# A change to a kernel

A Trainium2 kernel in raw Bass. Each change is traced through the code before it is run; then its result is given, and at the end why.

## The inputs

From the reference program:

~~~python
kernel_name = 'mk_lm_tower_d1_tok_ids768_r4_295233'
~~~

The reference program's inputs, by name, type and shape:

~~~text
x: int32 [32, 256]
mask_BS_i1_0: int32 [32, 256]
L0_tok_emb_word: float32 [8000, 192]
L0_tok_emb_pos: float32 [1024, 192]
L0_tok_emb_ln_s: float32 [192]
L0_tok_emb_ln_b: float32 [192]
L0_tok_Wq: float32 [4, 192, 192]
L0_tok_bq: float32 [4, 192]
L0_tok_Wk: float32 [4, 192, 192]
L0_tok_bk: float32 [4, 192]
L0_tok_Wv: float32 [4, 192, 192]
L0_tok_bv: float32 [4, 192]
L0_tok_Wo: float32 [4, 192, 192]
L0_tok_bo: float32 [4, 192]
L0_tok_ln1_s: float32 [4, 192]
L0_tok_ln1_b: float32 [4, 192]
L0_tok_W1: float32 [4, 192, 768]
L0_tok_b1: float32 [4, 768]
L0_tok_W2: float32 [4, 768, 192]
L0_tok_b2: float32 [4, 192]
L0_tok_ln2_s: float32 [4, 192]
L0_tok_ln2_b: float32 [4, 192]
L0_attn_W_attn: float32 [192, 576]
L0_attn_b_attn: float32 [576]
L0_attn_W_proj: float32 [192, 192]
L0_attn_b_proj: float32 [192]
L0_ffn_gate_weight: float32 [16, 192]
L0_ffn_Wg: float32 [16, 768, 192]
L0_ffn_Wu: float32 [16, 768, 192]
L0_ffn_Wd: float32 [16, 192, 768]
L0_ffn_Ws_g: float32 [384, 192]
L0_ffn_Ws_u: float32 [384, 192]
L0_ffn_Ws_d: float32 [192, 384]
~~~

## The kernel

This version passes the check below. Parts that the changes do not touch are left out, as marked.

~~~python
import numpy as np
import concourse.bass as bass
from concourse import mybir
from collections import namedtuple
from contextlib import ExitStack
F32 = mybir.dt.float32
BF16 = mybir.dt.bfloat16
I32 = mybir.dt.int32
ALU = mybir.AluOpType
ACT = mybir.ActivationFunctionType
AX = mybir.AxisListType.X
P = 128
D = 192
DC = 96
NH = 12
DH = 16
S = 256
W = 64
T = S // P
FF = 768
FC = FF // P
FS = 384
FSC = FS // P
E = 16
NST = 2
SLOTS = 6
STK = P
D64 = 64
SIG0 = D + D64
XROW = SIG0 + E
# ... lines 31 to 34 left out
ST = (0, 1)
# ... lines 36 to 40 left out
CAUSAL_STACK_LINKS = 7
MAX_LINKS = 2
TOK_BACK_LINKS = 7
# ... lines 44 to 49 stand in the diff
def constants():
    def cols(ranges, fn):
        m = np.zeros((P, SCOLS), np.float32)
# ... lines 53 to 58 left out
    masks = np.stack([
# ... lines 60 to 75 left out
    return {"c_eye": np.eye(P, dtype=np.float32), "c_masks": masks, "c_window": window, "c_rope": rope}
# ... lines 77 to 79 left out
    before = same & (r[:, None] < r[None, :])
# ... lines 81 to 108 left out
class Phase:
# ... lines 110 to 113 left out
    def value(self, key, it, k=None):
        n = self.n[key]
        return it * n + ((n if k is None else k) + (key in self.lifted))
    def wait(self, eng, key, s, it, k=None):
        assert k != 0 or key in self.lifted, key
        eng.wait_ge(self.sem[key][s], self.value(key, it, k))
    def wait_apart(self, eng, key, s, it, k, held, held_value):
        wait_apart(eng, self.sem[key][s], self.value(key, it, k), held, held_value)
    def inc(self, ins, key, s):
        ins.then_inc(self.sem[key][s], 16 if key in ("h_in", "am_in", "h_st", "x_st", "y_st", "s_st", "xp", "mr", "mT", "r_in") else 1)
def build(nc, a, out, B, L, V):
    ctx = ExitStack()
    with ctx:
        N = B * S
        NT = N // P
        PAIRS = B // NST
        NIT = L * PAIRS
        CAP = N // E * 2
        hbuf = nc.dram_tensor("hbuf", [(L + 1) * N + NST * S, D], F32, kind="Internal").ap()
# ... lines 133 to 140 left out
def embed(nc, a, hbuf, am_d, B, V, HROWS):
    N = B * S
    NT = N // P
    G = 4
# ... lines 145 to 147 left out
    with ExitStack() as ctx:
        sb = lambda name, shape, dt: ctx.enter_context(nc.sbuf_tensor("emb_" + name, shape, dt))
# ... lines 150 to 173 left out
        def _(sp):
# ... lines 175 to 181 left out
            for g in range(STEPS):
                sp.wait_ge(z_ok, g + 1)
                rows = hbuf[g * G * P:(g + 1) * G * P, :]
                sp.dma_start(rows.rearrange("(t p) d -> p t d", p=P), z[g % 2][:]).then_inc(z_out[g % 2], 16)
                if g == 0:
                    rows = hbuf[HROWS:HROWS + G * P, :]
                    sp.dma_start(rows.rearrange("(t p) d -> p t d", p=P), z[0][:]).then_inc(z_out[0], 16)
# ... lines 189 to 208 left out
        def _(dve):
# ... lines 210 to 223 left out
            src = 0
            for sh in (1, 2, 4, 8, 16, 32, 64):
# ... lines 226 to 229 left out
                src = 1 - src
# ... lines 231 to 234 left out
            def moments(g):
# ... lines 236 to 245 left out
                nc.vector.tensor_scalar(ve[u][:], mv[u][:, :, 1], 1e-12, None, ALU.add).then_inc(var_ok, 1)
            def normalise(g):
                u, e = g % 2, emb[:, g * G:(g + 1) * G, :]
                for t in range(G):
                    last = nc.vector.scalar_tensor_tensor(e[:, t, :], e[:, t, :], mv[u][:, t, 0:1], lnw[:, 0:D],
                                                          ALU.subtract, ALU.mult)
# ... lines 252 to 255 left out
                for t in range(G):
                    last = nc.vector.scalar_tensor_tensor(z[u][:, t, :], e[:, t, :], rstd[u][:, t:t + 1], lnw[:, D:2 * D],
                                                          ALU.mult, ALU.add)
# ... lines 259 to 264 left out
def tower(nc, a, hbuf, am_d, xs, sd, out, B, L):
    N = B * S
    NT = N // P
    PAIRS = B // NST
    NIT = L * PAIRS
    with ExitStack() as ctx:
        sb = lambda name, shape, dt: ctx.enter_context(nc.sbuf_tensor(name, shape, dt))
        sbs = lambda name, shape, dt: [sb(f"{name}{s}", shape, dt) for s in ST]
        sem = Semaphores(nc)
        banks = [ctx.enter_context(nc.psum_tensor(f"banks{s}", [P, 4, 512], F32)) for s in ST]
        bank = [[banks[s][:, i, :] for i in range(4)] for s in ST]
# ... lines 276 to 282 stand in the diff
        b1 = sb("b1", [P, FC], F32)
        L1S, L1B, B2 = (vec[:, i * D:(i + 1) * D] for i in range(3))
        L2S, L2B = (vec2[:, i * D:(i + 1) * D] for i in range(2))
        eye = sb("eye", [P, P], F32)
# ... lines 287 to 292 left out
        kb = sb("kb", [P, NT + T], F32)
        amc = sb("amc", [P, NT], F32)
        half = sb("half", [P, T], F32)
# ... lines 296 to 301 stand in the diff
        stack = sbs("stack", [P, T, 2, NH, STK], BF16)
        qkT = sbs("qkT", [P, 2 * NH, S], BF16)
        qT = [x[:, 0:NH, :] for x in qkT]
        kT = [x[:, NH:2 * NH, :] for x in qkT]
        oT = sbs("oT", [P, 3 * S], F32)
        mx = sbs("mx", [P, T, NH], F32)
        rows_of = lambda c: slice(0, DC + 1 - c)
        mrow = sbs("mrow", [P, T, P], BF16)
        mrT = sbs("mrT", [P, T, P], BF16)
        NPT = 8
        pT = sbs("pT", [P, NPT, SCOLS], F32)
        amb = sbs("amb", [P, S], F32)
        wam = sbs("wam", [P, T, S], F32)
        den = sbs("den", [P, T, NH], F32)
        att = sbs("att", [P, T, D], F32)
        resid = sbs("resid", [P, T, D], F32)
        resid2 = sbs("resid2", [P, T, D], F32)
        h1 = sbs("h1", [P, T, D], F32)
        hout = sbs("hout", [P, T, D], F32)
        stt = sbs("stt", [P, T, 6], F32)
# ... lines 322 to 328 stand in the diff
        w_qk, w_v, w_back, w_ffn = sem("w_qk"), sem("w_v"), sem("w_back"), sem("w_ffn")
        c_in, c_ok, kb_ok, half_ok = sem("c_in"), sem("c_ok"), sem("kb_ok"), sem("half_ok")
        common = dict(
            h_in=16, r_in=16, hT_ps=1, hT=1, qk_ps=2, v_ps=1, qk=2, v=1, stk=1, xp=32,
            qh=2, sc1=NH, mx=NH // 2, m=1, mr=16, mT=16, sc2=NH, p=NH, pv=NH, ot=1, otT_ps=2, att=1,
            aT_ps=1, aT=1, wo_ps=1, var1=1, rstd1=1, h1=1, h1T_ps=1, h1T=1)
# ... lines 335 to 341 stand in the diff
        flat_pT = lambda s: pT[s][:].rearrange("p a b -> p (a b)")
        def pe_transposes(src, dst):
            for c in range(2):
                for t in range(T):
                    last = nc.tensor.transpose(dst[0:DC, c * S + t * P:c * S + (t + 1) * P],
                                               src[:, t, c * DC:(c + 1) * DC], eye[:])
            return last
        def pe_hidden_T(ph, pe, G, F, causal):
# ... lines 350 to 352 left out
            ph.wait(pe, "x0" if causal else "h_in", s, G.it)
            ph.inc(pe_transposes((h1 if causal else hcur)[s], bank[s][0]), "hT_ps", s)
        def pe_qk(ph, pe, G, F):
            s = G.s
            ph.wait(pe, "hT", s, G.it)
            if F:
                ph.wait(pe, "mx", F.s, F.it)
            if G.wqk is not None:
                pe.wait_ge(w_qk, G.wqk)
            for t in range(T):
                for c in range(2):
                    last = nc.tensor.matmul(bank[s][1 + t][:, 0:2 * D], hTa[s][rows_of(c), c, t * P:(t + 1) * P],
                                            wqk[rows_of(c), c, :], start=(c == 0), stop=(c == 1))
                ph.inc(last, "qk_ps", s)
        def pe_v(ph, pe, V):
            s = V.s
            dst = bank[s][0]
            if V.wv is not None:
# ... lines 371 to 376 left out
        def pe_scores1(ph, pe, F, K, h, masks, qcols, causal):
            s = F.s
            if h == 0:
# ... lines 380 to 388 stand in the diff
            if h >= 4 and h % 2 == 0:
                ph.wait(pe, "mx", s, F.it, h // 2 - 1)
            dst = bank[s][h % 4]
# ... lines 392 to 396 left out
        def pe_scores2(ph, pe, K, V, h, masks, kcols):
            s = K.s
            if h == 1 and V:
                ph.wait(pe, "qk", V.s, V.it)
# ... lines 401 to 404 left out
            dst = bank[s][h % 2]
# ... lines 406 to 408 left out
                                        qT[s][:, h, f0:f0 + w], start=False, stop=(t == T - 1))
            ph.inc(last, "sc2", s)
        def pe_products(ph, pe, K, g, kcols):
# ... lines 412 to 417 stand in the diff
            (_, _, w0), (c1, f1, w1_) = kcols
            parts = [(0, 0, 0, w0), (1, c1, f1, w0 - f1), (1, c1 + w0 - f1, w0, f1 + w1_ - w0)]
            parts = [part for part in parts if part[3]]
            for n, (t, c0, f0, w) in enumerate(parts):
                for j in range(4):
                    last = nc.tensor.matmul(dst[32 * j:32 * j + 32, at + f0:at + f0 + w],
# ... lines 424 to 427 left out
        def pe_unkept(ph, pe, K):
            s = K.s
            ph.wait(pe, "wam", s, K.it)
            ph.wait(pe, "p", s, K.it, NH - 1)
            for t in range(T):
                for k in range(T):
                    last = nc.tensor.matmul(
                        bank[s][0][:, t * D:(t + 1) * D], wam[s][:, k, t * P:(t + 1) * P],
                        vaug[s][:, k, :, 0:DH], start=(k == 0), stop=(k == T - 1))
            ph.inc(last, "u_ps", s)
        def pe_output(ph, pe, K):
            s = K.s
            ph.wait(pe, "ot", s, K.it)
            for t in range(T):
                for g in range(3):
                    last = nc.tensor.transpose(bank[s][1 + t][:, g * P:(g + 1) * P],
                                               oT[s][:, g * S + t * P:g * S + (t + 1) * P], eye[:])
                ph.inc(last, "otT_ps", s)
        def pe_att_T(ph, pe, K):
            ph.wait(pe, "att", K.s, K.it)
            ph.inc(pe_transposes(att[K.s], bank[K.s][3]), "aT_ps", K.s)
        def pe_project(ph, pe, K):
            s = K.s
            ph.wait(pe, "aT", s, K.it)
            if K.wb is not None:
                pe.wait_ge(w_back, K.wb)
            for t in range(T):
                for c in range(2):
                    last = nc.tensor.matmul(bank[s][1][:, t * D:(t + 1) * D], hT[s][rows_of(c), c, t * P:(t + 1) * P],
# ... lines 457 to 526 stand in the diff
        def pe_scores(ph, pe, V, F, K):
            causal = ph is not tok
            qcols, kcols, masks = (CAUSAL_Q, CAUSAL_K, 2) if causal else (BAND_COLS, BAND_COLS, 0)
            for i in range(NH + LEAD):
                if F and i >= LEAD:
                    pe_scores1(ph, pe, F, K, i - LEAD, masks, qcols, causal)
# ... lines 533 to 536 left out
        def tensor_token(ph, pe, G, V, F, K, B):
# ... lines 538 to 546 left out
                pe_att_T(ph, pe, K)
            if V:
                pe_v(ph, pe, V)
# ... lines 550 to 561 stand in the diff
                pe_v(ph, pe, V)
            if G:
                pe_hidden_T(ph, pe, G, F, True)
            if K:
                pe_output(ph, pe, K)
            if G:
# ... lines 568 to 586 stand in the diff
            if K:
                ph.wait(act, "pv", K.s, K.it)
                if not causal:
                    ph.wait(act, "u_ps", K.s, K.it)
            ph.inc(nc.scalar.copy(vaug[s][:, :, :, 0:DH],
                                  bank[s][0][:, 0:2 * D].rearrange("p (t h d) -> p t h d", t=T, h=NH)), "v", s)
        def act_top(ph, act, G):
            s = G.s
            ph.wait(act, "xp", s, G.it, 0)
            for t in range(T):
                ph.wait(act, "qk_ps", s, G.it, t + 1)
                ph.inc(nc.scalar.copy(stack[s][:, t].rearrange("p s h (m d) -> p (s h) m d", d=DH)[:, :, 0, :],
                                      bank[s][1 + t][:, 0:2 * D].rearrange("p (x d) -> p x d", d=DH)), "qh", s)
        def act_qk(ph, act, G):
            s = G.s
            for t in range(T):
                ph.wait(act, "qk_ps", s, G.it, t + 1)
                ph.inc(nc.scalar.copy(qk[s][:, t].rearrange("p s h d -> p (s h d)"), bank[s][1 + t][:, 0:2 * D]), "qk", s)
        def act_probabilities(ph, act, K):
            s = K.s
            for h in range(NH):
# ... lines 608 to 610 left out
                ph.inc(nc.scalar.activation(pT[s][:, h % NPT, :], bank[s][h % 2][:, 0:SCOLS], ACT.Exp, scale=SCALE), "p", s)
            ph.wait(act, "pv", s, K.it, 8)
            nc.scalar.copy(oT[s][:, 0:2 * S], bank[s][2][:])
            ph.wait(act, "pv", s, K.it)
            ph.inc(nc.scalar.copy(oT[s][:, 2 * S:3 * S], bank[s][3][:, 0:S]), "ot", s)
        def act_hidden(ph, act, G):
            ph.wait(act, "hT_ps", G.s, G.it)
            ph.inc(nc.scalar.copy(hTa[G.s][0:DC], bank[G.s][0][0:DC, :]), "hT", G.s)
        def act_att(ph, act, K):
            ph.wait(act, "aT_ps", K.s, K.it)
# ... lines 621 to 627 stand in the diff
            if G:
                act_hidden(ph, act, G)
                act_top(ph, act, G)
# ... lines 631 to 634 left out
            if B:
                s = B.s
                act.wait_ge(w_ffn, B.wf)
# ... lines 638 to 645 stand in the diff
            if K:
                act_probabilities(ph, act, K)
            if V:
# ... lines 649 to 654 left out
            if B:
                s = B.s
                ph.wait(act, "lg_ps", s, B.it)
                ph.inc(nc.scalar.activation(sig[s][:], bank[1 - s][3][:, 0:T * E].rearrange("p (t e) -> p t e", e=E),
# ... lines 659 to 671 stand in the diff
                self.base = turn.it * ph.n[key]
            def link(self, fn):
                if self.k:
                    self.wait()
                self.inc(fn())
            def inc(self, ins):
                self.k += 1
                ins.then_inc(self.ph.sem[self.key][self.s], 1)
            def wait(self):
                self.dve.wait_ge(self.ph.sem[self.key][self.s], self.base + self.k)
# ... lines 682 to 693 left out
        def norm_var(ch, key, eps):
            s = ch.s
            ch.wait()
            ch.ph.inc(nc.vector.tensor_scalar(ve[s][:], mv[s][:, :, 1], eps, None, ALU.add), key, s)
        def norm_scale(ch, it, x, dst, key, done=None, twice=False):
            s = ch.s
            ch.ph.wait(ch.dve, key, s, it)
            for t in range(T):
                last = nc.vector.tensor_scalar(dst[:, t, :], x[:, t, :], mv[s][:, t, 0:1],
                                               rstd[s][:, t:t + 1], ALU.subtract, ALU.mult)
# ... lines 704 to 742 left out
        def dve_stack(ph, dve, ch, F, kbcol, split):
# ... lines 744 to 746 left out
            side = lambda w: stack[s][:, :, w].rearrange("p t h (m d) -> p t h m d", d=DH)
            ph.wait(dve, "qk", s, F.it)
# ... lines 749 to 761 left out
        def dve_row_max(ph, dve, F, p, qcols):
            s = F.s
            ph.wait(dve, "sc1", s, F.it, 2 * p + 2)
            src, at = banks[s][:, 2 * (p % 2):2 * (p % 2) + 2, :], slice(2 * p, 2 * p + 2)
# ... lines 766 to 804 left out
        def dve_add_unkept(ph, dve, ch, K):
            s = K.s
            ch.wait()
            ph.wait(dve, "u_ps", s, K.it)
            ph.inc(nc.vector.tensor_tensor(flat_tok(att[s]), flat_tok(att[s]), bank[s][0][:, 0:2 * D], ALU.add), "att", s)
# ... lines 810 to 816 left out
        def input_norm_end(ph, dve, turn):
            norm_scale(Chain(ph, dve, turn, "nl"), turn.it, hcur[turn.s], h1[turn.s], "rstd0", "x0")
        def vector_token(ph, dve, G, V, F, K, B):
# ... lines 820 to 829 left out
            if K:
                ph.wait(dve, "wo_ps", s, K.it)
                ph.wait(dve, "r_in", s, K.it)
                bc.inc(nc.vector.tensor_tensor(flat_tok(h1[s]), bank[s][1][:, 0:2 * D], flat_tok(resid[s]), ALU.add))
                bc.wait()
                norm_stats(bc, h1[s])
                norm_mean(bc)
                norm_var(bc, "var1", 1e-12)
                dve.wait_ge(w_back, K.wb)
                norm_center(bc, h1[s], L1S)
                norm_finish(bc, K.it, h1[s], "rstd1", L1B, "h1")
# ... lines 841 to 843 left out
            if B:
                b = B.s
                fc = Chain(ph, dve, B, "b2")
# ... lines 847 to 853 stand in the diff
            if B:
                ph.wait(dve, "r2", b, B.it)
                norm_stats(fc, hout[b])
            if V:
                dve_row_max(ph, dve, V, 1, BAND_COLS)
            if B:
                norm_mean(fc)
                norm_var(fc, "var2", 1e-12)
            if V:
                dve_row_max(ph, dve, V, 2, BAND_COLS)
            if B:
                dve.wait_ge(w_ffn, B.wf)
                norm_center(fc, hout[b], L2S)
            if V:
                dve_row_max(ph, dve, V, 3, BAND_COLS)
            if B:
                norm_finish(fc, B.it, hout[b], "rstd2", L2B, "h2")
# ... lines 871 to 873 left out
            if F:
                f = F.s
                ph.wait(dve, "am_in", f, F.it)
                ph.inc(nc.vector.tensor_tensor(wam[f][:], window[:], amb[f][:].unsqueeze(1).to_broadcast([P, T, S]),
                                               ALU.mult), "wam", f)
            if V:
                dve_row_max(ph, dve, V, 5, BAND_COLS)
        def vector_causal(ph, dve, G, V, F, K, B):
# ... lines 882 to 895 left out
            if G:
                sc = Chain(ph, dve, G, "sl")
                ph.wait(dve, "qk", G.s, G.it)
                rotary(nc.vector, sc.link, G.s, 1)
            if K:
                ph.wait(dve, "wo_ps", s, K.it)
                ph.wait(dve, "r_in", s, K.it)
                bc.inc(nc.vector.tensor_tensor(flat_tok(hout[s]), bank[s][1][:, 0:2 * D], flat_tok(resid[s]), ALU.add))
                ph.wait(dve, "x_st", s, K.it, 0)
                bc.wait()
                norm_stats(bc, hout[s])
                norm_mean(bc)
                norm_var(bc, "var1", 1e-5)
                norm_scale(bc, K.it, hout[s], xr[s][:, :, 0:D], "rstd1", "h1", twice=True)
                bc.end()
            if B:
                b = B.s
                gc = Chain(ph, dve, B, "b2")
                ph.wait(dve, "ex", b, B.it)
                gc.inc(nc.vector.tensor_scalar(sig[b][:], sig[b][:], 1.0, None, ALU.add))
                gc.wait()
                ph.inc(nc.vector.reciprocal(xr[b][:, :, SIG0:XROW], sig[b][:]), "sig", b)
                gc.end()
# ... lines 919 to 925 stand in the diff
                dve_stack(ph, dve, sc, G, kb[:, NT:NT + T], True)
# ... lines 927 to 933 stand in the diff
        def pool_rstd(ph, pool, turn, var, done):
            s = turn.s
            ph.wait(pool, var, s, turn.it)
            ph.inc(nc.gpsimd.tensor_tensor(rstd[s][:], ve[s][:], half[:], ALU.pow), done, s)
        def pool_token(ph, pool, G, V, F, K, B):
            if K:
                s = K.s
                pool_rstd(ph, pool, K, "var1", "rstd1")
                pool.wait_ge(w_back, K.wb)
                ph.wait(pool, "h1", s, K.it)
                ph.inc(nc.gpsimd.tensor_tensor(resid2[s][:], h1[s][:], B2.unsqueeze(1).to_broadcast([P, T, D]), ALU.add),
                       "hb2", s)
            if B:
                pool_rstd(ph, pool, B, "var2", "rstd2")
        def pool_causal(ph, pool, G, V, F, K, B):
            if F:
                input_rstd(ph, pool, F.s, F.it + 1)
            if K:
                pool_rstd(ph, pool, K, "var1", "rstd1")
            if G:
                s = G.s
                ph.wait(pool, "qk", s, G.it, 1)
# ... lines 956 to 1007 left out
        def setup_dve(dve):
            dve.wait_ge(c_in, 16 * 6)
            nc.vector.tensor_copy(eyeb[:], eye[:]).then_inc(c_ok, 1)
            nc.vector.tensor_copy(maskb[:], maskf[:]).then_inc(c_ok, 1)
            nc.vector.memset(kb[:, NT:], 0.0).then_inc(c_ok, 1)
            nc.vector.tensor_scalar(kb[:, 0:NT], kb_i[:], 0, -NEG_KEY, ALU.is_gt, ALU.mult).then_inc(kb_ok, 1)
            dve.wait_ge(kb_ok, 1)
            nc.vector.tensor_scalar(kb[:, 0:NT], kb[:, 0:NT], NEG_KEY, None, ALU.add).then_inc(c_ok, 1)
            for s in ST:
                nc.vector.memset(vaug[s][:], 0.0)
                nc.vector.memset(mrow[s][:], 0.0)
                nc.vector.memset(stack[s][:, :, :, :, DC:], 0.0).then_inc(kb_ok, 1)
            dve.wait_ge(kb_ok, 3)
            for s in ST:
                nc.vector.memset(vaug[s][:, :, :, DH:DH + 1], 1.0)
                nc.vector.memset(stack[s][:, :, 0, :, DC:DC + 1], 1.0)
                nc.vector.memset(stack[s][:, :, 1, :, DC + 1:DC + 3], -1.0).then_inc(c_ok, 1)
# ... lines 1025 to 1031 left out
        with nc.Block() as block:
            @block.sync
            def _(sp):
                sp.dma_start(eye[:], a["c_eye"]).then_inc(c_in, 16)
# ... lines 1036 to 1040 left out
                def load_h(it_in, s):
                    rows = hbuf[bass.ds(it_in * (NST * S) + s * S, S), :]
# ... lines 1043 to 1048 left out
                def load_residual(F):
                    s = F.s
                    tok.wait_apart(sp, "h1", s, F.it, 0, c_in, 96)
                    rows = hbuf[bass.ds(F.it * (NST * S) + s * S, S), :]
# ... lines 1053 to 1064 left out
                def load_masks(F):
                    tok.wait_apart(sp, "wam", F.s, F.it, None, c_in, 96)
                    load_am(F.pair + 1, F.s)
                def store(B):
                    s = B.s
                    tok.wait_apart(sp, "h2", s, B.it, None, c_in, 96)
                    rows = hbuf[bass.ds((B.it + PAIRS) * (NST * S) + s * S, S), :]
                    tok.inc(sp.dma_start(rows.rearrange("(t p) d -> p t d", p=P), hout[s][:]), "h_st", s)
                def load_qk(l):
                    sp.dma_start(wqk[:], a["wqkv"][bass.ds(l, 1), :, :, 0:2 * D].rearrange("o p c n -> (o p) c n")).then_inc(w_qk, 16)
                def load_v(l):
                    sp.dma_start(wv[:], a["wqkv"][bass.ds(l, 1), :, :, 2 * D:3 * D].rearrange("o p c n -> (o p) c n")).then_inc(w_v, 16)
                def load_back(l):
                    sp.dma_start(wo[:], a["wo"][bass.ds(l, 1)].rearrange("o p c n -> (o p) c n")).then_inc(w_back, 16)
                    sp.dma_start(vec[:], a["vec"][bass.ds(l, 1), 4 * D:7 * D].to_broadcast([P, 3 * D])).then_inc(w_back, 16)
                def load_ffn(l):
                    for dst, key in ((w1, "w1"), (w2, "w2")):
                        sp.dma_start(dst[:], a[key][bass.ds(l, 1)].rearrange("o p c n -> (o p) c n")).then_inc(w_ffn, 16)
                    sp.dma_start(vec2[:], a["vec"][bass.ds(l, 1), 7 * D:9 * D].to_broadcast([P, 2 * D])).then_inc(w_ffn, 16)
                    sp.dma_start(b1[:], a["b1"][bass.ds(l, 1)].rearrange("o p n -> (o p) n")).then_inc(w_ffn, 16)
# ... lines 1085 to 1096 left out
                def layer(l, last):
# ... lines 1098 to 1105 left out
                    tok.wait_apart(sp, "qk", 1, it + 1, None, c_in, 96)
# ... lines 1107 to 1115 left out
                    tok.wait_apart(sp, "hb2", 1, it + 1, None, c_in, 96)
# ... lines 1117 to 1138 left out
                for s in ST:
# ... lines 1140 to 1142 left out
                    sp.wait_ge(tok.sem["am_in"][s], 16 * (NIT + 1))
# ... lines 1144 to 1159 left out
            @block.tensor
            def _(pe):
                pe.wait_ge(c_ok, 9)
# ... lines 1163 to 1169 stand in the diff
        y_out = out.rearrange("b s d -> (b s) d")
        with nc.Block() as block:
            @block.sync
            def _(sp):
                sp.dma_start(gw[:], a["gw"]).then_inc(c_in, 16)
                def load_h(i, s):
                    rows = hbuf[bass.ds(i * (NST * S) + (L * N + s * S), S), :]
                    car.inc(sp.dma_start(hcur[s][:], rows.rearrange("(t p) d -> p t d", p=P)), "h_in", s)
                def sync_half(ph, sp, G, V, F, K, B):
                    if F:
                        s = F.s
                        ph.wait(sp, "x0", s, F.it)
                        load_h(F.it + 1, s)
                        ph.wait_apart(sp, "h1", s, F.it, 0, c_in, 16 * 7)
                        rows = hbuf[bass.ds(F.it * (NST * S) + (L * N + s * S), S), :]
                        ph.inc(sp.dma_start(resid[s][:], rows.rearrange("(t p) d -> p t d", p=P)), "r_in", s)
                    if V:
# ... lines 1187 to 1193 left out
                        for t in range(T):
                            ph.inc(sp.dma_start_transpose(qkT[s][:, :, t * P:(t + 1) * P],
                                                          stack[s][:, t].rearrange("p w h k -> p (w h k)")), "xp", s)
                    if F:
                        sp_maxima(ph, sp, F, c_in, 16 * 7)
                    if B:
                        s = B.s
                        rows = bass.ds(B.it * (NST * S) + s * S, S)
                        ph.wait(sp, "sig", s, B.it)
                        ph.inc(sp.dma_start(xs[rows, :].rearrange("(t p) d -> p t d", p=P), xr[s][:]), "x_st", s)
                        ph.wait_apart(sp, "sT", s, B.it, None, c_in, 16 * 7)
# ... lines 1205 to 1234 left out
def choose(nc, a, sd, ids_d, N, CAP):
    SEG = P // E
# ... lines 1237 to 1240 left out
    with ExitStack() as ctx:
        sb = lambda name, shape, dt: ctx.enter_context(nc.sbuf_tensor("sel_" + name, shape, dt))
# ... lines 1243 to 1245 left out
        before = sb("before", [P, P], F32)
# ... lines 1247 to 1252 left out
        eye = sb("eye_c", [P, P], F32)
# ... lines 1254 to 1286 left out
        def _(sp):
# ... lines 1288 to 1296 left out
            for u in range(2):
                sp.wait_ge(ids_st[u], 16 * (E // 2) + 1)
        @block.vector
        def _(dve):
# ... lines 1301 to 1306 left out
            with dve.Fori(0, 30) as k:
# ... lines 1308 to 1316 left out
                nc.vector.scalar_tensor_tensor(out=thr[:], in0=cand[:], scalar=flag[:], in1=thr[:],
                                               op0=ALU.mult, op1=ALU.max).then_inc(thr_ok, 1)
# ... lines 1319 to 1326 left out
            nc.vector.tensor_tensor_scan(scan[:], ones[:], eq[:], 0.0, ALU.mult, ALU.add).then_inc(blk_in, 1)
# ... lines 1328 to 1353 left out
            def tables(i):
                for u in range(2):
                    dve.wait_ge(idp_ok[u], i + 1)
                    rows = bass.ds((i * 2 + u) * SEG, SEG)
# ... lines 1358 to 1366 left out
                nc.vector.tensor_tensor(oh_lo[1][:, :, 1, :], oh_lo[1][:, :, 0, :],
                                        tileb[:].unsqueeze(2).to_broadcast([P, NTILE, 32]), ALU.mult).then_inc(oc[1], 1)
                for u in range(2):
# ... lines 1370 to 1373 left out
                    nc.vector.tensor_scalar(oh_lo[u][:, :, 0, :], oh_lo[u][:, :, 0, :], partc[:], None,
                                            ALU.mult).then_inc(oh_ok[u], 1)
            def read_ids(i):
# ... lines 1377 to 1379 left out
                for u in range(2):
                    dve.wait_ge(if_ok[u], i + 1)
                    dve.wait_ge(ids_st[u], i * 16 + 1)
                    nc.vector.scalar_tensor_tensor(out=ids_i[u][:], in0=ps_id[u][0:32, 32:64], scalar=float(P),
                                                   in1=ids_f[u][:], op0=ALU.mult, op1=ALU.add).then_inc(idi_ok[u], 1)
# ... lines 1385 to 1390 left out
        def _(pool):
            with pool.Fori(0, E // 2) as i:
                pool.wait_ge(oc[0], i + 1)
                nc.gpsimd.tensor_tensor(oh_lo[0][:, :, 1, :], oh_lo[0][:, :, 0, :],
                                        tileb[:].unsqueeze(2).to_broadcast([P, NTILE, 32]), ALU.mult).then_inc(by_tile, 1)
# ... lines 1396 to 1430 left out
def experts(nc, a, xs, ids_d, out, N, CAP):
    G = CAP // P
    HALF = 512
    NHALF = CAP // HALF
    y_out = out.rearrange("b s d -> (b s) d")
    U = (0, 1)
    with ExitStack() as ctx:
        sb = lambda name, shape, dt: ctx.enter_context(nc.sbuf_tensor("exp_" + name, shape, dt))
        sem = Semaphores(nc)
        eye = sb("eye_x", [P, P], F32)
# ... lines 1441 to 1447 left out
        sg = [sb(f"sg{u}", [P, HALF], F32) for u in U]
# ... lines 1449 to 1457 left out
        xT_ps, xT_v, xT_s, g_ps, u_ps, top_ps, sg_ok, hid_ok, y_ps, y_ok = (sem("x_xTp"), sem("x_xTv"), sem("x_xTs"), sem("x_gp"), sem("x_up"), sem("x_top"),
# ... lines 1459 to 1466 left out
        def _(sp):
            sp.dma_start(eye[:], a["c_eye"]).then_inc(eye_in, 16)
# ... lines 1469 to 1479 left out
            sp.wait_ge(y_st, 16 * G * E)
        @block.gpsimd
        def _(pool):
# ... lines 1483 to 1488 left out
            def scatter(i, u):
                if not (isinstance(i, int) and i * 2 + u == 0):
                    pool.wait_ge(y_st, (i * 2 + u) * (16 * G))
                for g in range(G):
                    if g % 2 == 0:
                        wait_apart(pool, y_ok, (i * 2 + u) * NX + (g // 2 + 2), eye_in, 16)
                    pool.indirect_dma_start(y_out, bass.IndirectOffsetOnAxis(ap=idx[u][:, g:g + 1], axis=0),
                                            yb[u][:, g, :], None, compute_op=ALU.add).then_inc(y_st, 16)
# ... lines 1497 to 1509 left out
        def _(act):
# ... lines 1511 to 1515 left out
            def gates(e):
                for k in range(NF):
                    act.wait_ge(g_ps, e * NF + k + 1)
                    act.wait_ge(hid_ok, e * NF + max(k, 1))
                    nc.scalar.activation(sg[k % 2][:], ps_g[k % 2][:], ACT.Silu).then_inc(sg_ok, 1)
# ... lines 1521 to 1529 left out
        def _(dve):
# ... lines 1531 to 1535 left out
            def hidden(e):
                for k in range(NF):
                    dve.wait_ge(sg_ok, e * NF + k + 2)
                    dve.wait_ge(u_ps, e * NF + k + 1)
# ... lines 1540 to 1561 left out
        def _(pe):
# ... lines 1563 to 1574 left out
            def gate_up(i, u):
# ... lines 1576 to 1579 left out
                def piece(n, c, top, start, stop):
# ... lines 1581 to 1587 left out
                    rows = slice(0, D64) if top else slice(D64, P)
# ... lines 1589 to 1592 left out
                    if stop:
                        last.then_inc(u_ps if n % 2 else g_ps, 1)
# ... lines 1595 to 1627 left out
            last_pair = E // 2 - 1
# ... lines 1629 to 1633 left out
def kernel(**inputs):
# ... lines 1635 to 1637 left out
    tok = {k[len("L0_tok_"):]: v for k, v in g.items() if k.startswith("L0_tok_")}
    B = g["x"].shape[0]
    L = tok["Wq"].shape[0]
    V = tok["emb_word"].shape[0]
    chunks = lambda w, p: np.swapaxes(w.reshape(w.shape[:-2] + (w.shape[-2] // p, p, w.shape[-1])), -3, -2)
    tr = lambda w: np.swapaxes(w, -1, -2)
    last_twice = lambda w: np.stack([w[..., 0:P, :], np.concatenate([w[..., P:D, :], w[..., P:D, :]], -2)], -2)
    z = lambda n: np.zeros(n, np.float32)
    one = lambda w: w[None]
    wqkv = np.concatenate([np.concatenate([tok["Wq"], tok["Wk"], tok["Wv"]], -1), one(g["L0_attn_W_attn"])])
    wo = np.concatenate([tok["Wo"], one(g["L0_attn_W_proj"])])
    w1 = np.concatenate([tok["W1"], one(np.concatenate([tr(g["L0_ffn_Ws_g"]), tr(g["L0_ffn_Ws_u"])], -1))])
    w2 = np.concatenate([tok["W2"], one(np.concatenate([tr(g["L0_ffn_Ws_d"]), z((FF - FS, D))]))])
    vec = np.concatenate([
        np.concatenate([tok[k] for k in ("bq", "bk", "bv", "bo", "ln1_s", "ln1_b", "b2", "ln2_s", "ln2_b")], -1),
        one(np.concatenate([g["L0_attn_b_attn"], g["L0_attn_b_proj"], z(5 * D)]))])
# ... lines 1654 to 1664 stand in the diff
    arrays.update(select_constants(B * S, P // E))
    nc = bacc.Bacc("TRN2", target_bir_lowering=False, num_devices=1)
    feed, aps = {}, {}
# ... lines 1668 to 1675 left out
~~~

## The check

Each version is built for the chip and then run in the instruction-level simulator with its race detector on. The run must end, and the outputs must be finite and agree with the reference within bounds. A version can fail by a data race, a semaphore race, a deadlock, NaN or inf, wrong values, a read of memory that it has not written, or a refusal by the build. The simulator fills memory that was never written with NaN and refuses most reads of bytes that still belong to an earlier tile.

## Change 1, to the kernel above

~~~diff
--- before.py
+++ after.py
@@ -44,6 +44,8 @@
 FFN_LINKS = 3
 CAUSAL_BACK_LINKS = 5
 SCORE_LINKS = 1
+NPAIR = 3
+UP_STEPS = ((0, 0), (0, 1), (1, 0), (0, 2), (2, 0), (1, 1), (2, 1), (1, 2), (2, 2))
 Turn = namedtuple("Turn", "s it pair wqk wv wb wf")
 PROD = (6, 10, 13)
 LEAD = 2
@@ -276,7 +278,7 @@
         wqk = sb("wqk", [DC + 1, 2, 2 * D], F32)
         wv = sb("wv", [DC + 1, 2, D], F32)
         wo = sb("wo", [DC + 1, 2, D], F32)
-        w1 = sb("w1", [DC, 2, FF], F32)
+        w1 = sb("w1", [P, 2, FF], F32)
         w2 = sb("w2", [P, FC, D], F32)
         vec = sb("vec", [P, 3 * D], F32)
         vec2 = sb("vec2", [P, 2 * D], F32)
@@ -296,6 +298,7 @@
         hcur = sbs("hcur", [P, T, D], F32)
         hTa = sbs("hTa", [DC + 1, 2, S], F32)
         hT = sbs("hT", [DC + 1, 2, S], F32)
+        nT = sbs("nT", [P, 2, S], F32)
         qk = sbs("qk", [P, T, 2, NH, DH], F32)
         rem = sbs("rem", [P, T, 2, NH, DH], F32)
         vaug = sbs("vaug", [P, T, NH, 32], F32)
@@ -322,7 +325,7 @@
         mv = sbs("mv", [P, T, 2], F32)
         ve = sbs("ve", [P, T], F32)
         rstd = sbs("rstd", [P, T], F32)
-        gw = sb("gw", [DC, 2, E], F32)
+        gw = sb("gw", [P, 2, E], F32)
         xr = sbs("xr", [P, T, XROW], F32)
         sig = sbs("sig", [P, T, E], F32)
         sT = sbs("sT", [E, S], F32)
@@ -335,7 +338,7 @@
         ctx.callback(sem.close)
         layer_sems = Semaphores(nc)
         tok = Phase(layer_sems, dict(
-            common, am_in=16, wam=1, u_ps=1, hb2=1, w1_ps=3, g=FC, w2_ps=1, r2=1, var2=1, rstd2=1, h2=1,
+            common, am_in=16, wam=1, u_ps=1, hb2=1, up2=NPAIR * 2, w1_ps=NPAIR, g=FC, w2_ps=1, r2=1, var2=1, rstd2=1, h2=1,
             h_st=16, sl=TOK_STACK_LINKS, fl=MAX_LINKS, bl=TOK_BACK_LINKS, b2=FFN_LINKS), "t",
             ("h1", "h1T", "r2", "h_st", "xp"))
         flat_tok = lambda x: x[:].rearrange("p t d -> p (t d)")
@@ -380,9 +383,7 @@
                 ph.wait(pe, "xp", s, F.it)
             if h == 0:
                 ph.wait(pe, "v", s, F.it)
-            if causal and h == 0 and K:
-                ph.wait(pe, "sT", K.s, K.it, 0)
-            if h == 1 and K:
+            if h == 0 and K:
                 ph.wait(pe, "y" if causal else "r2", K.s, K.it, 0)
             if h == 3:
                 ph.wait(pe, "h1T", s, F.it, 0)
@@ -412,6 +413,8 @@
             s = K.s
             if g == 0:
                 ph.wait(pe, "v", s, K.it)
+            if g == 2 and ph is not tok:
+                ph.wait(pe, "sT", s, K.it, 0)
             ph.wait(pe, "p", s, K.it, 4 * g + 4)
             dst = bank[s][2 + g // 2]
             at = (g % 2) * S
@@ -457,70 +460,79 @@
                                             wo[rows_of(c), c, :], start=(c == 0), stop=(c == 1))
             ph.inc(last, "wo_ps", s)
         def pe_h1_T(ph, pe, K, src, scored=None):
-            ph.wait(pe, "h1", K.s, K.it)
+            s = K.s
+            ph.wait(pe, "h1", s, K.it)
             if scored:
                 ph.wait(pe, "ex", scored.s, scored.it)
-            ph.inc(pe_transposes(src[K.s], bank[K.s][3]), "h1T_ps", K.s)
-        def up_bank(s, j):
-            return (bank[s][0], bank[s][3], bank[1 - s][2])[j]
-        def pe_up(ph, pe, B, F, j):
+            for t in range(T):
+                nc.tensor.transpose(bank[s][3][:, t * P:(t + 1) * P], src[s][:, t, 0:P], eye[:])
+                last = nc.tensor.transpose(bank[s][3][:, S + t * P:S + (t + 1) * P], src[s][:, t, D64:D], eye[:])
+            ph.inc(last, "h1T_ps", s)
+        def up_bank(s, f):
+            return (bank[s][0], bank[s][3], bank[1 - s][2], bank[s][1], bank[s][2], bank[1 - s][1])[f][:, 0:S]
+        def up_cols(ph, f):
+            at = f * P if ph is tok else (f % 2) * FS + (f // 2) * P
+            return slice(at, at + P)
+        def pe_up(ph, pe, B, G, F, K):
             s = B.s
-            if j == 0:
-                ph.wait(pe, "h1T", s, B.it)
+            ph.wait(pe, "h1T", s, B.it)
+            if ph is tok:
                 pe.wait_ge(w_ffn, B.wf)
-            if j == 0 and F:
+            if F:
                 ph.wait(pe, "mx", F.s, F.it)
-            for f in (2 * j, 2 * j + 1):
-                for c in range(2):
-                    last = nc.tensor.matmul(up_bank(s, j)[:, (f % 2) * S:(f % 2 + 1) * S],
-                                            w1[:, c, f * P:(f + 1) * P], hT[s][0:DC, c, :],
-                                            start=(c == 0), stop=(c == 1))
-            ph.inc(last, "w1_ps", s)
-        def pe_down(ph, pe, K):
-            s = K.s
-            for t in range(T):
-                for f in range(FC):
-                    if t == 0 and f in (0, FC - 2, FC - 1):
-                        ph.wait(pe, "g", s, K.it, max(FC - 2, f + 1))
-                    last = nc.tensor.matmul(bank[1 - s][1][:, t * D:(t + 1) * D],
-                                            flat_pT(s)[:, f * S + t * P:f * S + (t + 1) * P], w2[:, f, :],
-                                            start=(f == 0), stop=(f == FC - 1))
-            ph.inc(last, "w2_ps", s)
+            else:
+                ph.wait(pe, "r2" if ph is tok else "y", 1 - s, B.it, s)
+            if G:
+                ph.wait(pe, "qk", G.s, G.it)
+            for j, step in UP_STEPS:
+                if step == 2:
+                    ph.wait(pe, "up2", s, B.it, 2 * (j + 1))
+                if (j, step) == (2, 0) and K:
+                    ph.wait(pe, "var1", K.s, K.it)
+                for i in range(2):
+                    f = 2 * j + (i if step < 2 else 1 - i)
+                    c = i if step != 1 else 1 - i
+                    rows = slice(i * D64, (i + 1) * D64)
+                    last = nc.tensor.matmul(up_bank(s, f), w1[rows, c, up_cols(ph, f)], nT[s][rows, c, :],
+                                            start=(step == 0), stop=(step == 2))
+                    if step == 1:
+                        ph.inc(last, "up2", s)
+                if step == 2:
+                    ph.inc(last, "w1_ps" if ph is tok else "sh_ps", s)
+        def pe_down(ph, pe, B, t):
+            s = B.s
+            for f in range(FC):
+                if t == 0:
+                    ph.wait(pe, "g", s, B.it, f + 1)
+                last = nc.tensor.matmul(bank[1 - s][0][:, t * D:(t + 1) * D],
+                                        flat_pT(s)[:, f * S + t * P:f * S + (t + 1) * P], w2[:, f, :],
+                                        start=(f == 0), stop=(f == FC - 1))
+            if t == T - 1:
+                ph.inc(last, "w2_ps", s)
         def pe_logits(ph, pe, B):
             s = B.s
             ph.wait(pe, "h1T", s, B.it)
             for t in range(T):
                 for c in range(2):
-                    last = nc.tensor.matmul(bank[1 - s][3][:, t * E:(t + 1) * E], hT[s][0:DC, c, t * P:(t + 1) * P], gw[:, c, :],
+                    last = nc.tensor.matmul(bank[1 - s][3][:, t * E:(t + 1) * E], nT[s][:, c, t * P:(t + 1) * P], gw[:, c, :],
                                             start=(c == 0), stop=(c == 1))
             ph.inc(last, "lg_ps", s)
-        def pe_shared_up(ph, pe, B, F, f):
-            s = B.s
-            if f == 0:
-                ph.wait(pe, "h1T", s, B.it)
-            if f == 0 and not F:
-                ph.wait(pe, "sT", 1 - s, B.it, s)
-            for side in range(2):
-                for c in range(2):
-                    last = nc.tensor.matmul(up_bank(s, f)[:, side * S:(side + 1) * S],
-                                            w1[:, c, side * FS + f * P:side * FS + (f + 1) * P],
-                                            hT[s][0:DC, c, :], start=(c == 0), stop=(c == 1))
-            ph.inc(last, "sh_ps", s)
-        def pe_scores_T(ph, pe, B, V):
+        def pe_scores_T(ph, pe, B):
             s = B.s
             ph.wait(pe, "sig", s, B.it)
+            ph.wait(pe, "sh", s, B.it, 1)
+            for t in range(T):
+                last = nc.tensor.transpose(bank[s][3][0:E, t * P:(t + 1) * P], xr[s][:, t, SIG0:XROW], eye[:])
+            ph.inc(last, "sT_ps", s)
+        def pe_shared_down(ph, pe, B, V):
+            s = B.s
             if V:
                 ph.wait(pe, "v", V.s, V.it)
-            for t in range(T):
-                last = nc.tensor.transpose(bank[1 - s][0][0:E, t * P:(t + 1) * P], xr[s][:, t, SIG0:XROW], eye[:])
-            ph.inc(last, "sT_ps", s)
-        def pe_shared_down(ph, pe, B):
-            s = B.s
             for t in range(T):
                 for f in range(FSC):
                     if t == 0:
                         ph.wait(pe, "sh", s, B.it, f + 1)
-                    last = nc.tensor.matmul(bank[1 - s][1][:, t * D:(t + 1) * D],
+                    last = nc.tensor.matmul(bank[1 - s][0][:, t * D:(t + 1) * D],
                                             flat_pT(s)[:, (FSC + f) * S + t * P:(FSC + f) * S + (t + 1) * P],
                                             w2[:, f, :], start=(f == 0), stop=(f == FSC - 1))
             ph.inc(last, "dn_ps", s)
@@ -550,12 +562,15 @@
             if K:
                 pe_project(ph, pe, K)
             if B:
-                for j in range(FC // 2):
-                    pe_up(ph, pe, B, F, j)
+                pe_up(ph, pe, B, G, F, K)
+            if B and V:
+                ph.wait(pe, "v", V.s, V.it)
+            if B:
+                pe_down(ph, pe, B, 0)
             if K:
                 pe_h1_T(ph, pe, K, h1)
             if B:
-                pe_down(ph, pe, B)
+                pe_down(ph, pe, B, 1)
         def tensor_causal(ph, pe, G, V, F, K, B):
             pe_scores(ph, pe, V, F, K)
             if V:
@@ -568,19 +583,15 @@
                 pe_qk(ph, pe, G, F)
             if K:
                 pe_att_T(ph, pe, K)
-            if B:
-                pe_shared_up(ph, pe, B, F, 0)
             if K:
                 pe_project(ph, pe, K)
             if B:
                 pe_logits(ph, pe, B)
-                pe_shared_up(ph, pe, B, F, 1)
-                pe_shared_up(ph, pe, B, F, 2)
+                pe_up(ph, pe, B, G, F, K)
+                pe_scores_T(ph, pe, B)
+                pe_shared_down(ph, pe, B, V)
             if K:
                 pe_h1_T(ph, pe, K, xr, B)
-            if B:
-                pe_scores_T(ph, pe, B, V)
-                pe_shared_down(ph, pe, B)
         def act_v(ph, act, V, K, causal):
             s = V.s
             ph.wait(act, "v_ps", s, V.it)
@@ -621,7 +632,7 @@
             ph.inc(nc.scalar.copy(hT[K.s][0:DC], bank[K.s][3][0:DC, :]), "aT", K.s)
         def act_h1(ph, act, K):
             ph.wait(act, "h1T_ps", K.s, K.it)
-            ph.inc(nc.scalar.copy(hT[K.s][0:DC], bank[K.s][3][0:DC, :]), "h1T", K.s)
+            ph.inc(nc.scalar.copy(nT[K.s][:], bank[K.s][3][:]), "h1T", K.s)
         def scalar_token(ph, act, G, V, F, K, B):
             if K:
                 act_probabilities(ph, act, K)
@@ -638,8 +649,7 @@
                 for f in range(FC):
                     ph.wait(act, "w1_ps", s, B.it, f // 2 + 1)
                     ph.inc(nc.scalar.activation(flat_pT(s)[:, f * S:(f + 1) * S],
-                                                up_bank(s, f // 2)[:, (f % 2) * S:(f % 2 + 1) * S],
-                                                ACT.Gelu, bias=b1[:, f:f + 1]), "g", s)
+                                                up_bank(s, f), ACT.Gelu, bias=b1[:, f:f + 1]), "g", s)
             if K:
                 act_h1(ph, act, K)
         def scalar_causal(ph, act, G, V, F, K, B):
@@ -659,13 +669,12 @@
                                             ACT.Exp, scale=-1.0), "ex", s)
                 for f in range(FSC):
                     ph.wait(act, "sh_ps", s, B.it, f + 1)
-                    ph.inc(nc.scalar.activation(flat_pT(s)[:, f * S:(f + 1) * S], up_bank(s, f)[:, 0:S], ACT.Silu), "sg", s)
-            if K:
-                act_h1(ph, act, K)
-            if B:
+                    ph.inc(nc.scalar.activation(flat_pT(s)[:, f * S:(f + 1) * S], up_bank(s, 2 * f), ACT.Silu), "sg", s)
                 ph.wait(act, "sT_ps", s, B.it)
                 ph.wait(act, "s_st", s, B.it, 0)
-                ph.inc(nc.scalar.copy(sT[s][:], bank[1 - s][0][0:E, 0:S]), "sT", s)
+                ph.inc(nc.scalar.copy(sT[s][:], bank[s][3][0:E, 0:S]), "sT", s)
+            if K:
+                act_h1(ph, act, K)
         class Chain:
             def __init__(self, ph, dve, turn, key):
                 self.ph, self.dve, self.key, self.s, self.k = ph, dve, key, turn.s, 0
@@ -847,7 +856,7 @@
                 ph.wait(dve, "w2_ps", b, B.it)
                 ph.wait(dve, "hb2", b, B.it)
                 ph.wait(dve, "h_st", b, B.it, 0)
-                ph.inc(nc.vector.tensor_tensor(flat_tok(hout[b]), bank[1 - b][1][:, 0:2 * D], flat_tok(resid2[b]), ALU.add),
+                ph.inc(nc.vector.tensor_tensor(flat_tok(hout[b]), bank[1 - b][0][:, 0:2 * D], flat_tok(resid2[b]), ALU.add),
                        "r2", b)
             if V:
                 dve_row_max(ph, dve, V, 0, BAND_COLS)
@@ -919,7 +928,7 @@
                 for f in range(FSC):
                     ph.wait(dve, "sg", b, B.it, f + 1)
                     ph.inc(nc.vector.tensor_tensor(flat_pT(b)[:, (FSC + f) * S:(FSC + f + 1) * S],
-                                                   flat_pT(b)[:, f * S:(f + 1) * S], up_bank(b, f)[:, S:2 * S], ALU.mult),
+                                                   flat_pT(b)[:, f * S:(f + 1) * S], up_bank(b, 2 * f + 1), ALU.mult),
                            "sh", b)
             if G:
                 ph.wait(dve, "rot", G.s, G.it)
@@ -927,7 +936,7 @@
             if B:
                 ph.wait(dve, "dn_ps", b, B.it)
                 ph.wait(dve, "y_st", b, B.it, 0)
-                ph.inc(nc.vector.tensor_tensor(flat_tok(att[b]), bank[1 - b][1][:, 0:2 * D], flat_tok(hout[b]), ALU.add), "y", b)
+                ph.inc(nc.vector.tensor_tensor(flat_tok(att[b]), bank[1 - b][0][:, 0:2 * D], flat_tok(hout[b]), ALU.add), "y", b)
         def input_rstd(ph, pool, s, it):
             ph.wait(pool, "var0", s, it)
             ph.inc(nc.gpsimd.tensor_tensor(rstd[s][:], ve[s][:], half[:], ALU.pow), "rstd0", s)
@@ -1163,7 +1172,7 @@
                 token_layers(pe, tensor_token)
         layer_sems.close()
         car = Phase(sem, dict(
-            common, x0=1, var0=1, rstd0=1, lg_ps=1, ex=1, sig=1, sh_ps=3, sg=3, sh=3, sT_ps=1, sT=1,
+            common, x0=1, var0=1, rstd0=1, lg_ps=1, up2=NPAIR * 2, ex=1, sig=1, sh_ps=3, sg=3, sh=3, sT_ps=1, sT=1,
             dn_ps=1, y=1, x_st=16, s_st=16, y_st=16, nl=2, rot=4, sl=CAUSAL_STACK_LINKS, fl=MAX_LINKS, bl=CAUSAL_BACK_LINKS,
             b2=SCORE_LINKS), "c",
             ("h1", "h1T", "y", "sT", "s_st", "x_st", "y_st", "xp"))
@@ -1654,11 +1663,12 @@
     b1 = np.concatenate([tok["b1"], z((1, FF))]).reshape(L + 1, FC, P)
     bqkv = vec[:, 0:3 * D]
     bias_row = lambda w, b: np.concatenate([chunks(w, DC), np.stack([b, np.zeros_like(b)], 1)[:, None]], 1)
+    gate = np.insert(tr(g["L0_ffn_gate_weight"]), [P] * D64, 0.0, 0)
     arrays = {
         "x": g["x"], "mask": g["mask_BS_i1_0"], "emb_word": tok["emb_word"], "emb_pos": tok["emb_pos"][:S],
         "emb_ln": one(np.concatenate([tok["emb_ln_s"], tok["emb_ln_b"]])),
-        "wqkv": bias_row(wqkv, bqkv), "wo": bias_row(wo, vec[:, 3 * D:4 * D]), "w1": chunks(w1, DC), "w2": chunks(w2, P), "vec": vec,
-        "b1": tr(b1), "gw": chunks(tr(g["L0_ffn_gate_weight"]), DC), "ewg": last_twice(tr(g["L0_ffn_Wg"])),
+        "wqkv": bias_row(wqkv, bqkv), "wo": bias_row(wo, vec[:, 3 * D:4 * D]), "w1": np.stack([w1[:, 0:P], w1[:, D64:D]], 2), "w2": chunks(w2, P), "vec": vec,
+        "b1": tr(b1), "gw": chunks(gate, P), "ewg": last_twice(tr(g["L0_ffn_Wg"])),
         "ewu": last_twice(tr(g["L0_ffn_Wu"])), "ewd": chunks(tr(g["L0_ffn_Wd"]), P),
     }
     arrays.update(constants())
~~~

### Trace

1. Hunks in order.
 - New constants `NPAIR = 3` and a nine-entry `UP_STEPS`.
 - `w1` and `gw` go to P rows; new `nT` [P,2,S].
 - New semaphore `up2` (6 per turn) in both phases.
 - `pe_scores1`: the `r2`/`y` wait moves to `h == 0`, and the `sT` wait leaves.
 - `pe_products`: gains an `sT` wait at `g == 2`.
 - `pe_h1_T`: transposes 128-wide pieces.
 - `up_bank`: six banks, one f each, columns 0:S.
 - `pe_up`: contracts in 64-row pieces.
 - `pe_down`/`pe_shared_down`: write `bank[1 - s][0]`.
 - `pe_logits`: reads `nT`. `pe_scores_T`: writes `bank[s][3]`.
 - PE order, the ACT readers, the order of sT and h1 on ACT, the DVE readers, and host layouts of `w1`, `gw`.

2. Arithmetic of the split.
 - `nT` chunk 0 holds features 0..127 and chunk 1 holds 64..191; `np.stack([w1[:, 0:P], w1[:, D64:D]], 2)` gives [L+1,128,2,768] alike.
 - For f=2j: step 0 is c=0, rows 0:64, features 0..63. Step 1 is c=1, rows 0:64, features 64..127. Step 2 (i=1) is c=1, rows 64:128, features 128..191.
 - For f=2j+1: step 0 covers 128..191, step 1 is c=0 rows 64:128 covering 64..127, step 2 covers 0..63.
 - Each feature counts once, start is at step 0 and stop at step 2.

3. Does the gate count features 64..127 twice? `np.insert(..., [P] * D64, 0.0, 0)` puts 64 zero rows before row 128, giving 256 rows. Chunk 1 is 64 zeros then 128..191, so the overlap is multiplied by zero. The shape after `chunks` is [128,2,16], matching `gw`.

4. Is every byte of `nT` written? Transposes fill cols t*128 and S+t*128 on 128 partitions, so the whole 512-column bank is written before `nc.scalar.copy(nT[K.s][:], bank[K.s][3][:])`. These transposes read `xr` only in 0:D, written by `norm_scale`.

5. Row tiles. The Trainium skill's PSUM page says two row tiles must not write one bank at once. Steps 0 and 1 keep f=2j on rows 0:64 and f=2j+1 on rows 64:128, in different banks. Step 2 swaps them. It waits `up2` at 2(j+1): j=0 needs 2, given by (0,1); j=1 needs 4, given by (1,1); j=2 needs 6, given by (2,1). Each precedes its step 2 in `UP_STEPS`, so there is no self-deadlock, and six increments match `NPAIR * 2`.

6. Slots. The waits on F, G and `bank[1 - s]` fit alternating turns: with B.s = A, F and G are also on A, while K and V are on C. Up banks f=0..5 are A0, A3, C2, A1, A2, C1.
 - A0, A3: `mx` of F, and `h1T` for A3.
 - A1, A2: G's projection; `ph.wait(pe, "qk", G.s, G.it)`.
 - C2: otT of K, consumed before `att`, which `pe_att_T` awaited.
 - C1: K's `wo_ps`, read by the DVE sum; pair 2 (f=5) waits `var1`, incremented after that sum's chain wait.

7. Does `qk` cover the ACT reader `act_top` in token turns? `act_top` precedes the ACT work whose `aT` `pe_project` awaited, and the PSUM page gives ScalarE a strict FIFO queue. The line incrementing `qk` in token turns is left out. In `scalar_token` everything after the gelus is printed and in `vector_token` the tail around r2 shows no such producer, so no printed line puts it behind `pe_up`.

8. Down bank C0. V's projection lies there, so both paths wait `v` of V. K's `u_ps` there was consumed before `att`. The t=0 group closes before t=1 starts, so the second start clears no open sum; `pe_h1_T` between them goes to C3. DVE reads C0 for r2 or y.

9. Next writer of C0: the following half's F (on C) at h=0. The wait there is `r2`/`y` of K.s (now A), k=0, lifted: K.it + 1, exactly the previous half's B. The move from h==1 to h==0 is thus needed and present. With F gone, `pe_up` waits `r2`/`y` of 1-s with k=s: s=0 waits B.it+1, s=1 waits B.it+2, the preceding B in each case. Both keys are lifted, so the assert holds.

10. Reuse of the other up banks in the next half: `pe_down` waits `g` 1..6 and `pe_shared_down` waits `sh` 1..3, each following its `sg`. PE has therefore seen all readers finish before it moves on.

11. `pe_scores_T` on A3: f=1 lives there, read by DVE for `sh` 1, and PE waits that. The next writer is K's product g=2 in bank 3 of the same slot: the new wait `sT`, k=0, closes it. Draining with B alone, `pe_logits` writes bank[1-s][3], where the previous sT lay. It waits `h1T` of B, and ACT now issues `act_h1` after the `sT` copy, so that FIFO order closes it.

12. C3 within a causal half: aT is read before project; logits are read by `ex`; `pe_h1_T` waits `ex`. `nT` rewrite: `act_h1` waits `h1T_ps`, issued after the older B's matmuls, and TensorE matmuls complete in program order.

13. Cycles? Token: DVE does K's h1 before r2; PE issues down t=0, waits `h1`, then t=1; ACT runs all six gelus before `act_h1`. Causal: DVE does K's var1, then sig, sh, stack, y; PE does project, logits, up, scores_T, down. ACT does ex, silus, sT, h1. `sT_ps` needs sig, needing `ex`, needing `lg_ps`, all earlier. Moving `y` to h=0 asks only for work of the preceding DVE half; in token that r2 stands before the row maxima.

14. Operands and space. Gelu, Silu and the DVE product each read one PSUM tensor of [P,256]; the matmul operands both start at partition 0 or 64. `w1_ps=3` fits `f // 2 + 1`, `sh_ps` fits f+1. `up_cols` for causal gives gate (f even) and up (FS offset, f odd), matched by readers 2f and 2f+1. `nT` adds 4 KiB per partition; the tiles come to roughly 175 KiB, well short of the limit.

15. No printed line leaves a bank or operand unordered. The riskiest access is the step 2 row-tile swap into a shared bank, closed by `ph.wait(pe, "up2", s, B.it, 2 * (j + 1))`; next is the shared C1, closed by the `var1` wait. The forecast is a pass, with remaining doubt in the left-out lines.

Verdict before the run: it passes the check (chance of passing: 81 in 100).

### Result

The version passed the check. It also gave the right result on a Trainium2 chip.

## Why change 1 passed

A near version failed with a data race:

~~~text
PsumBankConflict: PSUM bank conflict (core 0): DVE READ(banks1) and the earlier PE WRITE(banks1) both use PSUM bank 4, partitions 0-31, and nothing orders them: the earlier instruction is PE instruction #21987 and engine DVE is only synchronized with PE instructions through #21986.
Prior Instruction I-7317 :  PE Matmult wait:S[w_ffn]>=256 out=[dt.float32@banks1_set:[[2048, 128], [1, 256]]] in=[dt.float32@nT1_set:[[512, 64], [1, 256]], dt.float32@w1_set:[[1536, 64], [1, 128]]] start_tensor_calc=True stop_tensor_calc=False tile_size=(64, 128) tile_position=(0, 0) 
[cut]
~~~

From that version to this one:

~~~diff
--- before.py
+++ after.py
@@ -481,4 +481,6 @@
             if F:
                 ph.wait(pe, "mx", F.s, F.it)
+            else:
+                ph.wait(pe, "r2" if ph is tok else "y", 1 - s, B.it, s)
             if G:
                 ph.wait(pe, "qk", G.s, G.it)
~~~

The place where the near version breaks is the draining half with no F. `pe_up` with s=1 writes f=0 into `up_bank(1, 0)`, which is `bank[1][0]`. The previous half's B on slot 0 put its down projection in that bank (`bank[1 - s][0]`), and DVE reads it for `r2` or `y`. With F, the PE passes the wait of `pe_scores1` at h == 0 first. Without F that wait is never issued.

The `else` line replaces it: `ph.wait(pe, "r2" if ph is tok else "y", 1 - s, B.it, s)`. Both keys are lifted, so s=0 waits for B.it + 1 and s=1 for B.it + 2, each met by the preceding B.

The near version lacks just these two lines. Its message names a PE write with `nT1` and `w1`, 256 columns, `start_tensor_calc=True`, against a DVE read of `banks1`, bank 4. That is the first up matmul of slot 1; its `w_ffn` wait places it in a token turn. The DVE read is likely the `r2` sum, since DVE is ordered only through PE #21986 and the write is #21987.

The rule comes from the message and the Trainium skill's PSUM page: two engines on one bank and quadrant must be ordered.

The trace in hindsight. The forecast was right. Step 9 decided it: it names the missing F, the `else` wait and the counts B.it+1 and B.it+2, which recount correctly. The near run settles that this wait is necessary, and the pass that its counts suffice in the simulator. Step 7 rested on left-out lines about where token turns increment `qk`; the pass shows no fault there but not the line. Step 14's "roughly 175 KiB" rests on shapes that are not all printed, so it cannot be recounted. The row-tile swap of step 5 closes by `up2` counts 2, 4 and 6; no run of a version without that wait is shown.

To carry over. When a PSUM result moves to another bank in a pipelined kernel, check each next writer in the draining halves too, where the turn whose wait used to order the reuse is absent.
